# A change to a kernel

A Trainium2 kernel in Tile. Each change is traced through the code before it is run; then its result is given, and at the end why.

## The inputs

The reference program's inputs, by name, type and shape:

~~~text
x: float32 [8, 128, 512]
itok_B_2_6: int32 [8]
itok_B_3_7: int32 [8]
itok_Bx16_0_63: int32 [8, 16]
itok_B_207_1644: int32 [8]
itok_B_0_7: int32 [8]
L0_cond_W_gate: float32 [1376, 512]
L0_cond_W_up: float32 [1376, 512]
L0_cond_W_down: float32 [512, 1376]
L0_cond_A_gate: float32 [1, 16, 16, 512]
L0_cond_B_gate: float32 [1, 16, 1376, 16]
L0_cond_A_up: float32 [1, 16, 16, 512]
L0_cond_B_up: float32 [1, 16, 1376, 16]
L0_cond_A_down: float32 [1, 16, 16, 1376]
L0_cond_B_down: float32 [1, 16, 512, 16]
L0_ffn_base_W: float32 [512, 512]
L0_ffn_router_W: float32 [8, 512]
L0_ffn_lora_A: float32 [8, 512, 16]
L0_ffn_lora_B: float32 [8, 16, 512]
L1_cond_A: float32 [8, 512, 16]
L1_cond_B: float32 [8, 16, 512]
L1_ffn_A: float32 [8, 16, 512]
L1_ffn_B: float32 [8, 512, 16]
L1_ffn_Wr: float32 [8, 512]
L1_ffn_br: float32 [8]
L2_cond_Wq: float32 [4096, 512]
L2_cond_Wk: float32 [1024, 512]
L2_cond_Wv: float32 [1024, 512]
L2_cond_Wo: float32 [512, 4096]
L2_cond_q_norm_w: float32 [128]
L2_cond_k_norm_w: float32 [128]
L2_cond_k_cache: float32 [64, 32, 8, 128]
L2_cond_v_cache: float32 [64, 32, 8, 128]
L2_ffn_W: float32 [512, 512]
L2_ffn_b: float32 [512]
L2_ffn_A: float32 [512, 32]
L2_ffn_Bmat: float32 [32, 512]
L2_ffn_LiMEs: float32 [8, 32]
L3_cond_W: float32 [512, 512]
L3_cond_Wr: float32 [8, 512]
L3_cond_A: float32 [8, 16, 512]
L3_cond_B: float32 [8, 512, 16]
L3_ffn_A_w: float32 [512, 512]
L3_ffn_B_w: float32 [512, 512]
L3_ffn_Wq_w: float32 [16, 512]
L3_ffn_keys: float32 [64, 16]
~~~

## The kernel

This version passes the check below. Parts that the changes do not touch are left out, as marked.

~~~python
import itertools
import math
from contextlib import ExitStack
from types import SimpleNamespace
import concourse.bass as bass
import concourse.tile as tile
from concourse import bass_isa, mybir
from concourse._compat import with_exitstack
F32 = mybir.dt.float32
I32 = mybir.dt.int32
AF = mybir.ActivationFunctionType
ALU = mybir.AluOpType
AX = mybir.AxisListType
PSUM = bass.MemoryType.PSUM
P = 128
NB = 8
NT = NB * P
D = 512
DC = D // P
TG = NT // 512
FF = 1376
NF = (FF + P - 1) // P
HQ, HK, HD = 32, 8, 128
L = 512
LK = L + P
NQ = 8
GK = HK // NQ
REP = HQ // HK
GQ = GK * REP
NEG = -1e30
BIG = 3e38
EPS_RMS = 1e-6
# ... lines 33 to 40 left out
def forward(ctx: ExitStack, tc: tile.TileContext, a: dict, out: bass.AP):
    nc = tc.nc
    pe, act, dve, pool, sp = nc.tensor, nc.scalar, nc.vector, nc.gpsimd, nc.sync
    def mm(o, lhsT, rhs, start, stop):
        pe.matmul(o, lhsT, rhs, start=start, stop=stop)
    const = ctx.enter_context(tc.tile_pool(name="const", bufs=1))
    xpool = ctx.enter_context(tc.tile_pool(name="xpool", bufs=1))
    ypool = ctx.enter_context(tc.tile_pool(name="ypool", bufs=1))
# ... lines 49 to 57 left out
    st = cg.enter_context(tc.tile_pool(name="st", bufs=2))
# ... lines 59 to 74 left out
    eps = const.tile([P, 1], F32, tag="eps", name="eps")
# ... lines 76 to 154 left out
        for qd in range(NQ):
# ... lines 156 to 171 left out
    HB = NB // TG
    def experts(tag, wmr, topk, mult, bias, wB, base, yT, evac, mid_of=None, width=136):
# ... lines 174 to 179 left out
        def mids(g, bank):
            m = sm.tile([P, HB, width], F32, tag="mid", name=f"mid_{tag}_{g}")
            for j in range(HB // 2):
                ps = bank([P, 2, width], f"midp_{tag}_{g}_{j}")
                for i in range(2):
                    t0 = (g * HB + 2 * j + i) * P
# ... lines 186 to 260 left out
    with c0:
# ... lines 262 to 269 left out
        idle = psp.tile([P, NT // 4], F32, tag="mm", name="idle")
# ... lines 271 to 275 left out
        def transposed(t, n, name, tag=None):
            k = (n + P - 1) // P
            r = w0.tile([P, k, P], F32, tag=tag or name, name=name)
            for q in range(0, k, 4):
                m = min(4, k - q)
                ps = psp.tile([P, 4, P], F32, tag="mm", name=f"{name}_{q}")
                full = [i for i in range(m) if (q + i + 1) * P <= n]
# ... lines 283 to 292 left out
        def slot(j):
            return slice(j * 32, (j + 1) * 32)
        def mmq(o, lhsT, rhs, start, stop):
            pe.matmul(o, lhsT, rhs, start=start, stop=stop, skip_group_check=True)
        def bank(name):
            return psp.tile([P, 2, NT // 4], F32, tag="mm", name=name)
# ... lines 299 to 330 left out
        xs = ypool.tile([P, TG, 4, 2, NT // 4], F32, tag="y", name="xs0")
# ... lines 332 to 349 left out
        def gates_by_seven(f, A):
# ... lines 351 to 358 left out
            B = []
            for g in range(TG):
# ... lines 361 to 373 left out
                B.append((one, two, six, p1, u, b21, b22, t4))
# ... lines 375 to 378 left out
            for (W, t), at in (((Bg, tgm), ((0, 0), (1, 1))), ((Bu, tum), ((2, 0), (1, 0)))):
                for g in range(TG):
                    for i, (k, h_) in enumerate(at):
                        j = 2 * g + i
                        mmq(B[g][k][:, h_], W[slot(j), fs], t[slot(j), :], False, True)
# ... lines 384 to 392 left out
        def lora_gates(f, banks):
            fw = min(P, FF - f * P)
            fs = slice(f * P, f * P + fw)
            for k, (B, t) in enumerate(((Bg, tgm), (Bu, tum))):
                for j in range(4):
                    mmq(banks[j][:fw, k, :], B[slot(j), fs], t[slot(j), :], False, True)
            for j in range(4):
                sg = st.tile([P, NT // 4], F32, tag=f"g{1 + j % 2}{j // 2}", name=f"sg_{f}_{j}", bufs=1)
                act.activation(sg[:fw], banks[j][:fw, 0, :], AF.Silu)
                dve.tensor_tensor(h[:fw, f, quarter(j)], sg[:fw], banks[j][:fw, 1, :], ALU.mult)
        NH = NF // 2
        wd = []
        for k in range(2):
# ... lines 406 to 411 left out
            last = FF - (NF - 1) * P
            sp.dma_start(t[:last, NF - 1, :], a["WdT"][(NF - 1) * P : FF, os_])
            wd.append(t)
# ... lines 415 to 435 left out
        kept = tc.keep_in_program_order
        with tc.issue_after(rows_known.ins):
            for g in range(TG):
                token_sums(g)
            A = weight_sums(1, second, dve)
# ... lines 441 to 443 left out
        for f in range(1, NF):
            after = f + 1 < NF and weight_sums(f + 1, gate_weights(f + 1))
            gates_by_seven(f, A)
            A = after
            for i in itertools.islice(angles, 3 * (f > 1)):
                kept(i)
            if f == NF // 2:
                AW = [down_weights(0, wop.tile([P, 3, NH, P], F32, tag="os", name="wds_0"))]
        cg.close()
        st = c0.enter_context(tc.tile_pool(name="st2", bufs=2, reuse_waits="tile"))
        wb1 = load_small(w0, "wb1", [P, D], a["wb1"], tag="Au")
        w11 = const.tile([P, 136], F32, tag="w11", name="w11")
        def ranks_to_ranks(wb1T):
            ps = psp.tile([P, 136], F32, tag="mm", name="w11p")
            for c in range(DC):
                mm(ps, wb1T[:, c, :], wmr1[:, c, :], c == 0, c == DC - 1)
            act.copy(w11, ps)
        tdm = w0.tile([P, NT // 4], F32, tag="tdm", name="tdm")
        def lora_down(AdT):
            ps = bank("td")
            for f in range(NF):
                fw = min(P, FF - f * P)
                for j in range(4):
                    mmq(ps[slot(j), 0, :], AdT[:fw, f, slot(j)], h[:fw, f, quarter(j)], f == 0, f == NF - 1)
            pair_masked(tdm, ps[:, 0, :])
        class Down:
            def __init__(self, g, k):
                self.g, self.k = g, k
                self.even, self.odd = (bank(f"dn_{g}_{k}_{j}") for j in range(2))
                self.p1, self.u = (
                    st.tile([P, NT // 4], F32, tag=n, name=f"{n}_dn_{g}_{k}") for n in ("dp", "du")
# ... lines 475 to 477 left out
            def into(self, o, l, r, start=False):
                for f in range(NH):
                    mmq(o, l[:, f, :], r[:, f, :], start and f == 0, False)
            def begin(self):
                a11, b11 = AW[self.k][0], HB_[self.g][0]
                self.into(self.even[:, 0], a11, b11, True)
                kept(act.copy(self.p1, self.even[:, 0]))
            def go_on(self):
# ... lines 486 to 497 left out
                last = FF - 2 * NH * P
                for (i, j), ps in self.c.items():
                    mmq(ps, wd[self.k][:last, 2 * NH, i * P : (i + 1) * P],
                        h[:last, 2 * NH, quarter(2 * self.g + j)], False, False)
            def lora(self):
                for (i, j), ps in self.c.items():
                    o, q = 2 * self.k + i, 2 * self.g + j
                    mmq(ps, Bd[slot(q), o * P : (o + 1) * P], tdm[slot(q), :], False, True)
            def out(self):
                for (i, j), ps in self.c.items():
                    y = y0[:, 2 * self.k + i, quarter(2 * self.g + j)]
                    if (i, j) == (0, 0):
                        act.copy(y, ps)
# ... lines 511 to 513 left out
            return psp.tile(shape, F32, tag="mm", name=name)
        HB_ = []
        downs = [Down(0, k) for k in range(2)]
        def meanwhile(blocks):
            HB_.append(blocks)
# ... lines 519 to 521 left out
            AW.append(down_weights(1, st.tile([P, 3, NH, P], F32, tag="wds", name="wds_1", bufs=1)))
# ... lines 523 to 525 left out
        h_sums(0, ypool.tile([P, 3, NH, NT // 4], F32, tag="y", name="hs_0"), meanwhile)
        for d in downs:
            d.go_on()
        h_sums(1, st.tile([P, 3, NH, NT // 4], F32, tag="hs", name="hs_1", bufs=1), HB_.append)
        y0 = ypool.tile([P, DC, NT], F32, tag="y", name="y0")
# ... lines 531 to 549 left out
    with psa:
# ... lines 551 to 557 left out
        att = attention(tc, a, x, ident, lens, kvrow, part, ww, wop, ypool, sums, rot, eps, ps_, c2, chunks, mm)
        l1 = att.scratch([P, DC * P + NT], "l1")
        wa1 = l1[:, 0 : DC * P].rearrange("p (c r) -> p c r", c=DC)
        sp.dma_start(wa1, chunks(a["wa1"]))
        t1 = l1[:, DC * P : DC * P + NT]
# ... lines 563 to 568 left out
        mids1, route1, mix1, outs1 = experts(
            "l1", None, None, 16.0, br.unsqueeze(1).to_broadcast([P, NB, 8]), wB1, None, None, add_to_x,
# ... lines 571 to 592 left out
        kept = nc.dram_tensor("kept_x", (P, DC, NT), F32, kind="Internal").ap()
# ... lines 594 to 596 left out
        late = cl.enter_context(tc.tile_pool(name="late", bufs=1, side="right"))
        def bank(tag, shape, name):
            return ps_.tile(shape, F32, tag=tag, name=name, bufs=2 if tag == "av" else 3)
        end = ending(
            tc, a, out, x, ident, bias3, experts, late,
# ... lines 602 to 604 left out
        y2 = att.run(late, end, bank)
        c2.close()
        c3 = ExitStack()
        w3 = c3.enter_context(tc.tile_pool(name="w3", bufs=1, reuse_waits="tile"))
# ... lines 609 to 625 left out
        end.layer3(lambda tag, shape, name: psp.tile(shape, F32, tag="mm", name=name), sums_checked)
    cl.close()
    redo = nc.values_load(redo_i[0:1, 0:1], min_val=0, max_val=1)
    with tc.If(redo > 0):
        sp.dma_start(x, kept)
        y2 = attention_any(tc, a, x, ident, lens, kvrow, part, ww, wop, ypool, eps, rows, chunks, mm)
        with ExitStack() as c3:
            late = c3.enter_context(tc.tile_pool(name="late_a", bufs=1, side="right"))
            w3 = c3.enter_context(tc.tile_pool(name="w3_a", bufs=1))
# ... lines 635 to 637 left out
                return psp.tile(shape, F32, tag="mm", name=name)
            end = ending(
                tc, a, out, x, ident, bias3, experts, late,
# ... lines 641 to 650 left out
def attention(tc, a, x, ident, lens, kvrow, part, ww, wop, ypool, sums, rot, eps, psa, c2, chunks, mm):
    nc = tc.nc
    pe, act, dve, pool, sp = nc.tensor, nc.scalar, nc.vector, nc.gpsimd, nc.sync
    NC = LK // P
    NP = NB // 2
# ... lines 656 to 660 left out
    hide = ap.tile([P, NB, 4], F32, tag="hide", name="hide")
    dve.tensor_tensor(
        hide,
        kpos.unsqueeze(1).to_broadcast([P, NB, 4]),
        lens.unsqueeze(2).to_broadcast([P, NB, 4]),
        ALU.is_ge,
    )
    dve.tensor_scalar(hide, hide, NEG, None, ALU.mult)
    tabs = {}
    for m in ("k", "q"):
        ws = ap.tile([P, NB, HD], F32, tag="ts" + m, name="ts" + m)
        wx = ap.tile([P, NB, HD], F32, tag="tx" + m, name="tx" + m)
        for dst, w, tr in ((ws, straight[m], "cos"), (wx, crossed[m], "sin")):
            for i in range(2):
                h = slice(i * 64, (i + 1) * 64)
                pool.tensor_tensor(
                    dst[:, :, h], w[:, h].unsqueeze(1).to_broadcast([P, NB, 64]), trig[tr], ALU.mult
# ... lines 678 to 680 left out
    for k in range(4):
        vals.append(ap.tile([P, NC, HD], F32, tag=f"vals{k}", name=f"vals{k}"))
# ... lines 683 to 685 left out
    wk = c2.enter_context(tc.tile_pool(name="wk", bufs=2))
    kc = a["k_cache"].rearrange("g s (q h) d -> (g s q) (h d)", q=NQ)
    vc = a["v_cache"].rearrange("g s (q h) d -> (g s q) (h d)", q=NQ)
    steps = [(qd, p) for qd in range(NQ) for p in range(NP)]
    S = {n: {} for n in range(len(steps))}
# ... lines 691 to 698 stand in the diff
    HW = REP * HD // 2
    def blocks(dst_pool, tag, name, n):
        raw = dst_pool.tile([P, 4, 2 * n], F32, tag=tag + "7", name=name)
        sums_ = dst_pool.tile([P, 4, 2, n], F32, tag=tag + "s", name=name + "_s")
        b11, b12, b21, b22 = (raw[:, 2 * i : 2 * i + 2, j * n : (j + 1) * n] for i in range(2) for j in range(2))
# ... lines 704 to 709 left out
    def weights(qd):
        W[qd] = w = blocks(ww, "q", f"q7_{qd}", KW)
# ... lines 712 to 718 left out
    def gather(n, what):
        qd, p = steps[n]
        t = []
        for j in range(2):
# ... lines 723 to 732 left out
            t.append(d)
        S[n][what + "c"] = t
    def combine(t, a11, a12, a21, a22):
        s1, s2, s3, s4 = (t[:, k] for k in range(4))
        for o, l, r, op in (
            (s1, a21, a22, ALU.add), (s2, s1, a11, ALU.subtract),
            (s3, a11, a21, ALU.subtract), (s4, a12, s2, ALU.subtract),
# ... lines 740 to 749 stand in the diff
        n = u.shape[2]
        def into(o, l, r, start):
            for c in range(2):
                pe.matmul(
                    o, l[:, c, :], r[:, c, :], start=start and c == 0, stop=c == 1, skip_group_check=True
                )
        one = psa.tile([P, n], F32, tag="mm", name=f"{name}_one", bufs=3)
        p6, p5, fresh = two()
        six = psa.tile([P, n], F32, tag="mm", name=f"{name}_six", bufs=3)
        into(one, a11, b11, True)
        act.copy(u[:, 0], one)
# ... lines 761 to 766 left out
        between()
        into(one, a12, b21, False)
        c11(one)
        into(p5, s4, b22, False)
        c12(p5, u[:, 1])
        into(six, a22, t4, False)
        c21(six, u[:, 1])
        out2(u[:, 1])
        out4(u[:, 2])
    def nothing(_):
        pass
    def project(n):
        q = wk.tile([P, 2, REP, HD], F32, tag="q", name=f"q_{n}", bufs=1)
        k = wk.tile([P, 2, 1, HD], F32, tag="k", name=f"k_{n}", bufs=1)
        def places(j, i):
            heads = q[:, j, 2 * i : 2 * i + 2, :].rearrange("p h d -> p (h d)")
            if i:
                return (heads, slice(0, HW)), (vals[n % 2 * 2 + j][:, 4, :], slice(HW, KW))
            return (heads, slice(HD, KW)), (k[:, j, 0, :], slice(0, HD))
        def put(j, i):
            def f(ps, u):
                for to, at in places(j, i):
                    dve.tensor_tensor(to, ps[:, at], u[:, at], ALU.add)
            return f
        def copied(ps):
            for to, at in places(0, 0):
                act.copy(to, ps[:, at])
        def two():
            p6 = psa.tile([P, KW], F32, tag="st", name=f"q_six_{n}", bufs=3)
            return p6, psa.tile([P, KW], F32, tag="mm", name=f"q_five_{n}", bufs=3), True
        seven(
            S[n]["A"], W[steps[n][0]].B, f"q_{n}",
            wk.tile([P, 3, KW], F32, tag="u", name=f"uq_{n}", bufs=1), two, nothing, nothing,
            copied, put(0, 1), put(1, 0), put(1, 1),
        )
        S[n].update(q=q, k=k)
    def rotate(n):
        ssq = wk.tile([P, 2, REP + 1], F32, tag="ssq", name=f"ssq_{n}")
        def crossed_terms(m, t, nh):
            full, part_ = [P, 2, nh, HD], [P, 2, nh, 64]
            ws, wx = (w[:, pair(n), :] for w in tabs[m])
            r = wk.tile(full, F32, tag="r" + m, name=f"r{m}_{n}", bufs=1)
            u = wk.tile(full, F32, tag="v" + m, name=f"v{m}_{n}", bufs=1)
            for lo, hi in ((0, 64), (64, 0)):
                kept(pool.tensor_tensor(
                    u[:, :, :, lo : lo + 64], t[:, :, :, hi : hi + 64],
                    wx[:, :, lo : lo + 64].unsqueeze(2).to_broadcast(part_), ALU.mult,
                ))
            kept(dve.tensor_tensor(r, t, ws.unsqueeze(2).to_broadcast(full), ALU.mult))
            return r, u
        def squares(m, t, nh, at):
            for j in range(2):
                for i in range(nh):
                    sq = wk.tile([P, HD], F32, tag="sq", name=f"sq{m}_{n}_{j}_{i}", bufs=1)
                    kept(act.activation(
                        sq, t[:, j, i, :], AF.Square, accum_out=ssq[:, j, at + i : at + i + 1]
                    ))
        q, k = S[n]["q"], S[n]["k"]
        S[n]["rq"] = crossed_terms("q", q, REP)
        squares("q", q, REP, 0)
        S[n]["rk"] = crossed_terms("k", k, 1)
        S[n]["rest"] = lambda: squares("k", k, 1, REP)
        S[n]["ssq"] = ssq
    def normed(n):
# ... lines 831 to 844 stand in the diff
        kT = wk.tile([P, 4, 8, 32], F32, tag="kT", name=f"kT_{n}")
# ... lines 846 to 852 stand in the diff
            ))
        kept(sp.dma_start(kT, turned[n].rearrange("b i a m d -> (b i) a m d")))
        s["kT"] = kT
    def turn(n):
        s = S[n]
        ps = psa.tile([P, 2, P], F32, tag="mm", name=f"kTn_{n}", bufs=3)
        for j in range(2):
            pe.transpose(ps[:, j, :], s["k"][:, j, 0, :], ident)
        s["kn"] = wk.tile([P, 2, P], F32, tag="kTn", name=f"kTs_{n}")
        dve.tensor_copy(s["kn"], ps)
        qT = []
        for j in range(2):
            ps = psa.tile([P, 512], F32, tag="mm", name=f"qTp_{n}_{j}", bufs=3)
            for i in range(REP):
                pe.transpose(ps[:, i * P : (i + 1) * P], s["q"][:, j, i, :], ident)
            t = wk.tile([P, REP * P], F32, tag="qT", name=f"qT_{n}_{j}", bufs=3)
            act.copy(t, ps)
            qT.append(t)
        s["qT"] = qT
    def weigh(n, j):
        s = S[n]
        b = 2 * steps[n][1] + j
        pT = wk.tile([P, NC, REP, P], F32, tag="pT", name=f"pT_{n}_{j}")
        for c in range(NC):
            ps = psa.tile([P, REP * P], F32, tag="st", name=f"st_{n}_{j}_{c}", bufs=3)
# ... lines 878 to 884 stand in the diff
        t, u = (wk.tile([P, REP * P], F32, tag=f"part{k}", name=f"part{k}_{n}_{j}", bufs=1) for k in range(2))
        c = [pT[:, k, :, :].rearrange("p i t -> p (i t)") for k in range(NC)]
        for o, l, r in ((t, c[0], c[1]), (u, c[2], c[3]), (t, t, u), (t, t, c[4])):
            kept(dve.tensor_tensor(o, l, r, ALU.add))
        S[n]["part", j] = t
    def divisors(n, j):
        t = S[n]["part", j]
        ps = psa.tile([P, P], F32, tag="mm", name=f"sum_{n}_{j}", bufs=3)
        for i in range(REP):
            pe.matmul(
                ps[32 * i : 32 * i + 32, :], ones, t[:, i * P : (i + 1) * P], start=True, stop=True,
                skip_group_check=True,
            )
        R = wk.tile([P, REP * P], F32, tag="R", name=f"R_{n}_{j}")
        r = wk.tile([P, P], F32, tag="r", name=f"r_{n}_{j}", bufs=1)
        kept(dve.reciprocal(r, ps))
        for i in range(REP):
            kept(dve.tensor_copy(R[0:32, i * P : (i + 1) * P], r[32 * i : 32 * i + 32, :]))
        for i in range(1, 4):
            kept(sp.dma_start(R[32 * i : 32 * i + 32, :], R[0:32, :]))
        kept(sp.dma_start(sums[2 * n + j : 2 * n + j + 1, :], R[0:1, :]))
        S[n]["R", j] = R
    def mix(n, j, pT):
        if "oT" not in S[n]:
            S[n]["oT"] = late[0].tile([P, 2, REP, P], F32, tag="oT", name=f"oT_{n}")
        v = vals[n % 2 * 2 + j]
        ps = psa.tile([P, REP * P], F32, tag="av", name=f"av_{n}_{j}")
        for c in range(NC):
            mm(ps, v[:, c, :], pT[:, c, :, :].rearrange("p i t -> p (i t)"), c == 0, c == NC - 1)
        kept(dve.tensor_tensor(S[n]["oT"][:, j].rearrange("p i t -> p (i t)"), ps, S[n]["R", j], ALU.mult))
    def outputs(n):
        oT = S[n]["oT"]
        S[n]["oA"] = combine(
            late[0].tile([P, 4, 2, P], F32, tag="os", name=f"os_{n}"),
            *(oT[:, j, 2 * h : 2 * h + 2, :] for j in range(2) for h in range(2)),
        )
    def leave(n, between=lambda: None):
        qd, p = steps[n]
        A = S[n]["oA"]
        y2 = Y[0]
        def y(j, i):
            return y2[:, 2 * p + j, i * HW : (i + 1) * HW]
        def put(j, i):
            return lambda ps, u=None: dve.tensor_tensor(y(j, i), ps, y(j, i), ALU.add)
        def to_last(u):
            kept(pool.tensor_tensor(y(1, 1), u, y(1, 1), ALU.add))
        def to_middle(u):
            t = y2[:, 2 * p : 2 * p + 2, :].rearrange("p j d -> p (j d)")[:, HW : 3 * HW]
            t = t.rearrange("p (k d) -> p k d", k=2)
            kept(pool.tensor_tensor(t, t, u.unsqueeze(1).to_broadcast([P, 2, HW]), ALU.add))
        def two():
            t = psa.tile([P, 2, HW], F32, tag="mm", name=f"wo_two_{n}", bufs=3)
            return t[:, 0], t[:, 1], False
        seven(
            A, WO[qd].B, f"wo_{n}", wk.tile([P, 3, HW], F32, tag="u", name=f"uo_{n}", bufs=1), two, to_middle, to_last,
            put(0, 0), put(0, 1), put(1, 0), put(1, 1), between,
        )
    Y = []
    def scratch(shape, name):
        return wk.tile(shape, F32, tag="pT", name=name)
    late = []
    def begin():
# ... lines 947 to 959 stand in the diff
        late.append(pool_)
        y2 = ypool.tile([P, NB, D], F32, tag="y", name="y2")
        Y.append(y2)
        pool.memset(y2, 0.0)
# ... lines 964 to 966 left out
        running.append(True)
        end.prepare(bank)
        tokens(2)
        WO[0].factors()
        last = None
# ... lines 972 to 985 stand in the diff
                leave(n - 1, lambda: rotate(after))
            elif last:
                leave(n - 1)
            if after:
                if n + 2 == len(steps):
                    end.load_w2()
                    end.load_aw()
                    end.shifted()
                normed(after)
                gather(after, "v")
                if n + 2 < len(steps):
                    if steps[n + 2][1] == 0:
                        weights(steps[n + 2][0])
                    else:
                        tokens(n + 2)
            if last and p == 0:
                out_weights(qd)
# ... lines 1003 to 1009 stand in the diff
                gather(n + 2, "k")
                if steps[n + 2][1] == 0 and n:
                    W[steps[n + 2][0]].factors()
                    tokens(n + 2)
            if n and p == 0:
                WO[qd].factors()
            if qd == NQ - 1 and p:
                for j in range(2):
                    end.turn(y2, 2 * (p - 1) + j, bank)
# ... lines 1019 to 1024 stand in the diff
        leave(n)
        return y2
    return SimpleNamespace(begin=begin, first=first, run=run, scratch=scratch)
def rotary(tc, rp, tp, lens, part, rows, kept):
# ... lines 1029 to 1040 left out
    def steps():
        yield dve.tensor_scalar(pos, lens, part, None, ALU.add)
        yield dve.tensor_tensor(
            ang, pos.unsqueeze(2).to_broadcast(shape), freq.unsqueeze(1).to_broadcast(shape), ALU.mult
# ... lines 1045 to 1057 left out
        for n, scale in (("q", 1.0 / math.sqrt(HD)), ("k", 1.0)):
            w, wx = norms[n], crossed[n]
            yield dve.tensor_scalar(straight[n], w, scale, None, ALU.mult)
            yield dve.tensor_scalar(wx[:, 0:64], w[:, 64:128], -scale, None, ALU.mult)
            yield dve.tensor_scalar(wx[:, 64:128], w[:, 0:64], scale, None, ALU.mult)
    def last():
        for n in trig:
            kept(act.activation(trig[n], red[n], AF.Sin))
    return (trig, straight, crossed), steps(), last
def attention_any(tc, a, x, ident, lens, kvrow, part, ww, wop, ypool, eps, rows, chunks, mm):
# ... lines 1068 to 1070 left out
    with ExitStack() as c2:
        rp = c2.enter_context(tc.tile_pool(name="rp", bufs=1))
        psa = c2.enter_context(tc.tile_pool(name="psa", bufs=2, space=PSUM))
        with tc.tile_pool(name="ra", bufs=1) as tp:
            (trig, straight, crossed), angles, last = rotary(tc, rp, tp, lens, part, rows, lambda i: i)
            for _ in angles:
                pass
            last()
        kpos = rp.tile([P, LK], F32, tag="kpos", name="kpos")
        with tc.tile_pool(name="kpos_i", bufs=1) as tp:
# ... lines 1081 to 1085 left out
        wk = c2.enter_context(tc.tile_pool(name="wk", bufs=2))
        kvrow = kvrow["v"]
        kc = a["k_cache"].rearrange("g s (q h) d -> (g s q) (h d)", q=NQ)
        vc = a["v_cache"].rearrange("g s (q h) d -> (g s q) (h d)", q=NQ)
        def rope(src, n, nh, tabs, tag):
            s4 = src.rearrange("p (h d) -> p h d", d=HD)
            ws, wx = tabs
            t = wk.tile([P, nh, HD], F32, tag="ra" + n, name=f"ra_{tag}")
            u = wk.tile([P, nh, HD], F32, tag="rb" + n, name=f"rb_{tag}")
            dve.tensor_tensor(t, s4, ws.unsqueeze(1).to_broadcast([P, nh, HD]), ALU.mult)
            for lo, hi in ((0, 64), (64, 0)):
                pool.tensor_tensor(
                    u[:, :, lo : lo + 64],
                    s4[:, :, hi : hi + 64],
                    wx[:, lo : lo + 64].unsqueeze(1).to_broadcast([P, nh, 64]),
# ... lines 1101 to 1104 left out
        W = {}
        def weights(qd):
# ... lines 1107 to 1111 left out
            for g in range(GK):
# ... lines 1113 to 1115 left out
                wq.append(t)
            W[qd] = (wkv, wq)
        def out_weights(qd):
            wo = []
            for g in range(GK):
# ... lines 1121 to 1123 left out
                wo.append(t)
# ... lines 1125 to 1135 left out
        def project(qd, b):
            wkv, wq = W[qd]
# ... lines 1138 to 1142 left out
            for n in ("q", "k"):
                ws = wk.tile([P, HD], F32, tag="ts" + n, name=f"ts{n}_{id_}")
                wx = wk.tile([P, HD], F32, tag="tx" + n, name=f"tx{n}_{id_}")
                for dst, w, tr in ((ws, straight[n], "cos"), (wx, crossed[n], "sin")):
                    pool.tensor_tensor(
                        dst.rearrange("p (i j) -> p i j", i=2),
                        w.rearrange("p (i j) -> p i j", i=2),
                        trig[tr][:, b, :].unsqueeze(1).to_broadcast([P, 2, 64]),
# ... lines 1151 to 1153 left out
            mask = wk.tile([P, LK], F32, tag="mask", name=f"mask_{id_}")
            dve.tensor_scalar(mask, kpos, lens[:, b : b + 1], NEG, ALU.is_ge, ALU.mult)
            ssq = wk.tile([P, GQ + GK], F32, tag="ssq", name=f"ssq_{id_}")
            def squares(ps, nh, at, tag):
                sq = wk.tile([P, nh, HD], F32, tag="sq", name=f"sq_{tag}", bufs=1)
                act.activation(sq, ps.rearrange("p (h d) -> p h d", d=HD), AF.Square)
                dve.tensor_reduce(ssq[:, at : at + nh], sq, AX.X, ALU.add)
            ps = psa.tile([P, 512], F32, tag="mm", name=f"kv_{id_}")
            for c in range(DC):
                mm(ps[:, 0 : 2 * nk], x[:, c, tok], wkv[:, c, :], c == 0, c == DC - 1)
            kv = wk.tile([P, 2 * nk], F32, tag="kv", name=f"kvs_{id_}")
            act.copy(kv, ps[:, 0 : 2 * nk])
            squares(kv[:, 0:nk], GK, GQ, f"k_{id_}")
            qs = []
            for g in range(GK):
                ps = psa.tile([P, 512], F32, tag="mm", name=f"q_{id_}_{g}")
                for c in range(DC):
                    mm(ps, x[:, c, tok], wq[g][:, c, :], c == 0, c == DC - 1)
                t = wk.tile([P, REP * HD], F32, tag="qraw", name=f"qs_{id_}_{g}")
                act.copy(t, ps)
                squares(t, REP, g * REP, f"q_{id_}_{g}")
                qs.append(t)
            rs = wk.tile([P, GQ + GK], F32, tag="rs", name=f"rs_{id_}")
            act.activation(rs, ssq, AF.Sqrt, bias=eps, scale=1.0 / HD)
            dve.reciprocal(rs, rs)
            nrs = wk.tile([P, GQ], F32, tag="nrs", name=f"nrs_{id_}")
            dve.tensor_scalar(nrs, rs[:, 0:GQ], -1.0, None, ALU.mult)
            k1 = wk.tile([P, nk], F32, tag="k1", name=f"k1_{id_}")
            dve.tensor_tensor(
                k1.rearrange("p (h d) -> p h d", d=HD),
                kv[:, 0:nk].rearrange("p (h d) -> p h d", d=HD),
                rs[:, GQ : GQ + GK].unsqueeze(2).to_broadcast([P, GK, HD]),
# ... lines 1186 to 1189 left out
            return dict(id=id_, qs=qs, k=k2, kn=kn, vn=vn, kv=kv, mask=mask, nrs=nrs)
        def turn(s):
            id_ = s["id"]
            kT = wk.tile([P, GK, LK], F32, tag="kT", name=f"kT_{id_}")
            ps = psa.tile([P, GK, P], F32, tag="mm", name=f"kTn_{id_}")
# ... lines 1195 to 1198 left out
            for g in range(GK):
                ps = psa.tile([P, 512], F32, tag="mm", name=f"kTc_{id_}_{g}")
# ... lines 1201 to 1203 left out
                ps = psa.tile([P, 512], F32, tag="mm", name=f"qTp_{id_}_{g}")
                for i in range(REP):
                    pe.transpose(ps[:, i * P : (i + 1) * P], s["qs"][g][:, i, :], ident)
                t = wk.tile([P, REP * P], F32, tag="qT", name=f"qT_{id_}_{g}", bufs=4)
                act.copy(t, ps)
                qT.append(t)
# ... lines 1210 to 1216 left out
        def softmax(s, g, i, sc, pT, id_):
            neg = wk.tile([P, LK], F32, tag="neg", name=f"neg_{id_}")
            least = wk.tile([P, 1], F32, tag="least", name=f"least_{id_}", bufs=4)
# ... lines 1220 to 1223 left out
            tot = wk.tile([P, 1], F32, tag="tot", name=f"tot_{id_}", bufs=4)
            act.activation(neg, neg, AF.Exp, bias=least, scale=-1.0, accum_out=tot)
            dve.reciprocal(tot, tot)
# ... lines 1227 to 1230 left out
            if i % 2:
                act.copy(pT[:, :, i, :], src)
            else:
                dve.tensor_copy(pT[:, :, i, :], src)
        def mix(s, qd, b, g, pT, id_):
            ps = psa.tile([P, 512], F32, tag="mm", name=f"av_{id_}")
# ... lines 1237 to 1240 left out
            oT = wk.tile([P, REP * P], F32, tag="oT", name=f"oT_{id_}", bufs=1)
            act.copy(oT, ps)
            ps = psa.tile([P, 512], F32, tag="mm", name=f"wo_{id_}")
# ... lines 1244 to 1258 left out
        steps = [(qd, b) for qd in range(NQ) for b in range(NB)]
        WO = {}
        def prepare(n):
            qd, b = steps[n]
            if b == 0:
                weights(qd)
            return project(qd, b)
        s = prepare(0)
        turn(s)
        for n, (qd, b) in enumerate(steps):
            more = n + 1 < len(steps)
            for g in range(GK):
                pT = wk.tile([P, LK // P, REP, P], F32, tag="pT", name=f"pT_{qd}_{b}_{g}", bufs=1)
                for i in range(REP):
                    sc = scores(s, g, i, f"{qd}_{b}_{g}_{i}")
                    queue.append((s, qd, b, g, i, sc, pT))
                    drain(LAG)
                    at = g * REP + i
                    if b == 0 and at == LAG:
                        WO[qd] = out_weights(qd)
                    if more and at == LAG:
                        later = prepare(n + 1)
                    if more and at == GQ - 2:
# ... lines 1282 to 1286 left out
def ending(tc, a, out, x, ident, bias3, experts, early, tile_of_w2, tile_of_aw, chunks, mm):
# ... lines 1288 to 1290 left out
    NA = NT // 2 // P
    HB = NB // TG
# ... lines 1293 to 1295 left out
    def slot(j):
        return slice(j * 32, (j + 1) * 32)
    def mmq(o, lhsT, rhs, start, stop):
        return pe.matmul(o, lhsT, rhs, start=start, stop=stop, skip_group_check=True)
    def small(name, shape, src):
        t = early.tile(shape, F32, tag=name, name=name)
# ... lines 1302 to 1308 stand in the diff
    bcol = small("bcol", [P, DC], a["b2c"])
    WH = early.tile([P, DC, 16], F32, tag="WH", name="WH")
    sp.dma_start(WH[:, :, 0:8], chunks(a["W2T"])[:, :, 0:8])
    b16 = early.tile([P, 16], F32, tag="b16", name="b16")
    pool.memset(b16, 0.0)
    sp.dma_start(b16[:, 0:8], a["b8"].partition_broadcast(P))
    zq = early.tile([P, TG, P], F32, tag="zq", name="zq")
    hd = early.tile([P, NA, 16], F32, tag="hd", name="hd")
    def prepare(bank):
        pt = bank("mm", [P, D], "A2Tp")
        for c in range(DC):
            pe.transpose(pt[:32, c * P : (c + 1) * P], A2[:, c, :], ident)
        A2T = early.tile([32, D], F32, tag="oT", name="A2T")
        act.copy(A2T, pt[:32])
        ps = bank("mm", [P, DC, 8], "alp")
        for c in range(DC):
            mm(ps[:, c, :], A2T[:, c * P : (c + 1) * P], LiT, True, True)
        act.copy(WH[:, :, 8:16], ps)
    W = {}
    def load_w2():
        W["2"] = tile_of_w2([P, DC, D], "WT2")
        sp.dma_start(W["2"], chunks(a["W2T"]))
    def load_aw():
# ... lines 1332 to 1354 stand in the diff
    H = {}
    def shifted():
        for g in range(TG):
            pool.tensor_tensor(
                x[:, :, half(g)], x[:, :, half(g)], bcol.unsqueeze(2).to_broadcast([P, DC, 512]), ALU.add
            )
    def product(b, tag, bank):
        ps = bank(tag, [P, DC, P], f"h_{b}")
# ... lines 1363 to 1369 stand in the diff
    sm = early
    Z = {}
    def routing():
        n8 = [P, NA, 8]
# ... lines 1374 to 1382 left out
        dve.tensor_scalar(top, top, EPS_RMS, 2.0, ALU.max, ALU.mult)
        dve.reciprocal(top, top)
# ... lines 1385 to 1387 left out
        def over8(t):
            return t.unsqueeze(2).to_broadcast(n8)
# ... lines 1390 to 1396 left out
        dve.reciprocal(s, s)
# ... lines 1398 to 1402 left out
        dve.tensor_tensor(m, p, first[:, :, 1:2].to_broadcast(n8), ALU.subtract)
        act.activation(m, m, AF.Exp, scale=-2.0)
        dve.tensor_scalar(m, m, 1.0, None, ALU.add)
        dve.reciprocal(m, m)
# ... lines 1407 to 1410 left out
        dve.reciprocal(s2, s2)
        dve.tensor_tensor(p, p, over8(s2), ALU.mult)
        Z["p"] = p
    def gains(bank):
# ... lines 1415 to 1419 left out
        act.copy(pT, pt[:8].rearrange("p i t -> p (i t)"))
        pm = bank("mm", [P, TG, 64], "pmix")
        for g in range(TG):
            for j in range(HB):
                b = g * HB + j
                mmq(pm[slot(j), g, :], Li, pT[:, b * 64 : (b + 1) * 64], g == 0, True)
        zp = L3.w3.tile([P, TG, P], F32, tag="zp", name="zp")
        dve.scalar_tensor_tensor(
# ... lines 1428 to 1430 left out
            pm.unsqueeze(3).to_broadcast([P, TG, 64, 2]),
# ... lines 1432 to 1435 left out
    def delta(g):
        zp, Bm = Z["zp"], L3.Bm
        for o in range(DC):
            for j in range(HB):
                mmq(H[g * HB + j][:, o, :], Bm[slot(j), o * P : (o + 1) * P], zp[slot(j), g, :], False, True)
# ... lines 1441 to 1444 left out
    def open3(w3, ex_sm):
# ... lines 1446 to 1451 left out
        for j in range(4):
            sp.dma_start(L3.Bm[slot(j), :], a["Bmat"])
# ... lines 1454 to 1460 left out
        L3.steps = experts("l3", L3.wmr, "logits", 2.0, bias3, None, None, x, None, width=WR)
        L3.zgT = w3.tile([P, DC, NT], F32, tag="zgT", name="zgT")
    def copied(shape, name, ps, dst=None):
        t = L3.w3.tile(shape, F32, tag=name, name=name) if dst is None else dst
        act.copy(t, ps)
        return t
    def weights_turned(bank):
        L3.W = L3.w3.tile([P, DC, D], F32, tag="W3", name="W3")
        for o in range(DC):
# ... lines 1470 to 1472 left out
            copied(None, None, ps.rearrange("p c d -> p (c d)"), L3.W[:, o, :])
        ps = bank("mm", [P, DC, P], "wB3p")
        for o in range(DC):
            pe.transpose(ps[:, o, :], L3.wB[:, o * P : (o + 1) * P], ident)
        L3.wBT = copied([P, DC, P], "wB3T", ps)
        ps = bank("mm", [P, D], "wq3p")
        for o in range(DC):
            pe.transpose(ps[:16, o * P : (o + 1) * P], L3.wq[:, o, :], ident)
        L3.wqT = copied([16, D], "wq3T", ps[:16])
    def fold_scores(bank):
        ps = bank("mm", [P, DC, NE], "kwp")
        for o in range(DC):
            mm(ps[:, o, :], L3.wqT[:, o * P : (o + 1) * P], L3.keysT, True, True)
        kw = copied([P, DC, NE], "kw3", ps)
        ps = bank("mm", [P, DC, NE], "fkp")
        for d in range(DC):
            for o in range(DC):
                mm(ps[:, d, :], L3.W[:, o, d * P : (d + 1) * P], kw[:, o, :], o == 0, o == DC - 1)
        copied(None, None, ps, L3.wmr[:, :, 136:WR])
        ps = bank("mm", [P, NE], "gkp")
        for o in range(DC):
            mm(ps, L3.wBT[:, o, :], kw[:, o, :], o == 0, o == DC - 1)
        L3.GK = copied([P, NE], "gk3", ps)
    def fold_ranks(bank):
        L3.F = L3.w3.tile([P, DC, D], F32, tag="F3", name="F3")
        for d in range(DC):
            ps = bank("mm", [P, D], f"fp_{d}")
            for o in range(DC):
                mm(ps, L3.W[:, o, d * P : (d + 1) * P], W["a"][:, o, :], o == 0, o == DC - 1)
            copied(None, None, ps, L3.F[:, d, :])
        ps = bank("mm", [P, D], "gp")
        for o in range(DC):
            mm(ps, L3.wBT[:, o, :], W["a"][:, o, :], o == 0, o == DC - 1)
        L3.G = copied([P, D], "g3", ps)
    gates = {}
    def scores(g, bank):
        M, T = L3.steps[4:]
        w3 = L3.w3
        n64 = [P, HB, NE]
        ps = bank("mm", n64, f"sc3_{g}")
# ... lines 1513 to 1526 left out
        dve.tensor_tensor(gate, sc, top[:, :, 0:1].to_broadcast(n64), ALU.subtract)
# ... lines 1528 to 1533 left out
        dve.reciprocal(s, s)
        dve.tensor_tensor(gate, gate, s.unsqueeze(2).to_broadcast(n64), ALU.mult)
        gates[g] = gate
    G3 = {}
    def ranks(g, bank):
        T = L3.steps[5]
        for i in range(HB):
# ... lines 1541 to 1546 left out
            dve.tensor_tensor(
                zg.rearrange("p (e r) -> p e r", r=NR),
                ps.rearrange("p (e r) -> p e r", r=NR),
                gates[g][:, i, :].unsqueeze(2).to_broadcast([P, NE, NR]),
# ... lines 1551 to 1553 left out
    def turned(g, bank):
        for i in range(HB):
# ... lines 1556 to 1559 left out
            act.copy(L3.zgT[:, :, b * P : (b + 1) * P], ps)
    def last(g, bank):
# ... lines 1562 to 1584 left out
    def layer3(bank, between=lambda: None):
        mids, route, mix = L3.steps[:3]
# ... lines 1587 to 1601 left out
        between()
        last(0, bank)
        ranks(1, bank)
        turned(1, bank)
        last(1, bank)
# ... lines 1607 to 1610 left out
def arrays_of(i):
# ... lines 1612 to 1614 left out
    h["xT"] = i["x"].reshape(NT, D).T
# ... lines 1616 to 1627 left out
    def mid_and_router(A, router):
        return np.concatenate([A, router.T], axis=1)
# ... lines 1630 to 1642 left out
    h["A2"], h["Bmat"] = i["L2_ffn_A"], i["L2_ffn_Bmat"]
# ... lines 1644 to 1652 left out
def kernel(**inputs):
# ... lines 1654 to 1661 left out
    out = nc.dram_tensor("out_0", (D, NT), F32, kind="ExternalOutput").ap()
# ... lines 1663 to 1666 left out
~~~

## The check

Each version is built for the chip and then run in the instruction-level simulator with its race detector on. The run must end, and the outputs must be finite and agree with the reference within bounds. A version can fail by a data race, a semaphore race, a deadlock, NaN or inf, wrong values, a read of memory that it has not written, or a refusal by the build. The simulator fills memory that was never written with NaN and refuses most reads of bytes that still belong to an earlier tile. Tile gives a tile its slot at its first write; tiles of one tag take their slots in the order in which the code first writes them, while other ready work may be reordered; a deadlock over slots is found when the kernel is built.

## Change 1, to the kernel above

~~~diff
--- before.py
+++ after.py
@@ -691,8 +691,8 @@
     turned = nc.dram_tensor("turned", (len(steps), 4, 32, 4, 8, 32), F32, kind="Internal").ap()
     W, WO = {}, {}
     running = []
-    def kept(i):
-        return tc.keep_in_program_order(i) if running or i.ins.engine == pool.engine else i
+    def kept(i, always=False):
+        return tc.keep_in_program_order(i) if always or running or i.ins.engine == pool.engine else i
     def pair(n):
         p = steps[n][1]
         return slice(2 * p, 2 * p + 2)
@@ -740,10 +740,20 @@
         ):
             kept(dve.tensor_tensor(o, l, r, op))
         return a11, a12, a22, s1, s2, s3, s4
+    kept_sums = {}
     def tokens(n):
-        b = 2 * steps[n][1]
+        qd, p = steps[n]
+        b = 2 * p
+        if 0 < qd < NQ - 1 and p in kept_sums:
+            S[n]["A"] = kept_sums[p]
+            return
         parts = [x[:, 2 * h : 2 * h + 2, (b + j) * P : (b + j + 1) * P] for j in range(2) for h in range(2)]
-        S[n]["A"] = combine(wk.tile([P, 4, 2, P], F32, tag="xs", name=f"xs_{n}", bufs=1), *parts)
+        if 0 < qd < NQ - 1:
+            if not kept_sums:
+                late.append(late[0].tile([P, NP, 4, 2, P], F32, tag="yT", name="xs_all"))
+            S[n]["A"] = kept_sums[p] = combine(late[1][:, p], *parts)
+        else:
+            S[n]["A"] = combine(wk.tile([P, 4, 2, P], F32, tag="xs", name=f"xs_{n}", bufs=1), *parts)
     def seven(A, B, name, u, two, out2, out4, c11, c12, c21, c22, between=lambda: None):
         a11, a12, a22, s1, s2, s3, s4 = A
         b11, b21, b22, t1, t2, t3, t4 = B
@@ -831,14 +841,15 @@
         s = S[n]
         s["rest"]()
         rs = wk.tile([P, 2, REP + 1], F32, tag="rs", name=f"rs_{n}")
-        kept(act.activation(rs, s["ssq"], AF.Sqrt, bias=eps, scale=1.0 / HD))
-        for r, u in (s["rk"], s["rq"]):
+        for m in "kq":
+            r, u = s["r" + m]
             kept(dve.tensor_tensor(r, r, u, ALU.add))
-        kept(dve.reciprocal(rs, rs))
-        for m, at, nh in (("k", REP, 1), ("q", 0, REP)):
-            r = s["r" + m][0]
-            dve.tensor_tensor(r, r, rs[:, :, at : at + nh].unsqueeze(3).to_broadcast([P, 2, nh, HD]), ALU.mult)
             s[m] = r
+        kept(dve.tensor_scalar(rs, s["ssq"], 1.0 / HD, EPS_RMS, ALU.mult, ALU.add))
+        kept(pool.tensor_single_scalar(rs, rs, -0.5, ALU.pow))
+        full = [P, 2, REP, HD]
+        kept(dve.tensor_tensor(s["q"], s["q"], rs[:, :, 0:REP].unsqueeze(3).to_broadcast(full), ALU.mult))
+        s["rs"] = rs
     def turn_cached(n):
         s = S[n]
         t = wk.tile([P, 4, 8, 32], F32, tag="kt", name=f"kt_{n}", bufs=1)
@@ -846,7 +857,7 @@
         for j in range(2):
             kept(dve.transpose(
                 t[:, :, 4 * j : 4 * j + 4, :], s["kc"][j].rearrange("p c (b d) -> p b c d", b=4)
-            ))
+            ), True)
         for q in range(4):
             kept(sp.dma_start(
                 turned[n, :, :, q].rearrange("b i m d -> i b m d"), t[32 * q : 32 * q + 32]
@@ -878,7 +889,10 @@
             mm(ps, s["kT"][:, c, 4 * j : 4 * j + 4, :] if c < 4 else s["kn"][:, j, :], s["qT"][j], True, True)
             act.activation(
                 pT[:, c, :, :].rearrange("p i t -> p (i t)"), ps, AF.Exp,
-                bias=hide[:, b, c : c + 1] if c < 4 else 0.0,
+                **(
+                    dict(bias=hide[:, b, c : c + 1]) if c < 4
+                    else dict(bias=0.0, scale=s["rs"][:, j, REP : REP + 1])
+                ),
             )
         return pT
     def added(n, j, pT):
@@ -947,13 +961,14 @@
         weights(0)
         out_weights(0)
         gather(0, "k")
-        turn_cached(0)
         gather(0, "v")
         gather(1, "k")
         W[0].factors()
     def first(n):
         tokens(n)
         project(n)
+        if n == 0:
+            turn_cached(n)
         rotate(n)
         normed(n)
     def run(pool_, end, bank):
@@ -972,14 +987,15 @@
         for n, (qd, p) in enumerate(steps):
             after = n + 1 if 0 < n < len(steps) - 1 else None
             pT = weigh(n, 0)
+            if last:
+                divisors(n - 1, 1)
             added(n, 0, pT)
             if last:
                 mix(n - 1, 1, last)
-            divisors(n, 0)
-            if last:
                 outputs(n - 1)
             if after:
                 project(after)
+            divisors(n, 0)
             if n + 1 < len(steps):
                 turn_cached(n + 1)
             if after:
@@ -1003,7 +1019,6 @@
             last = weigh(n, 1)
             added(n, 1, last)
             mix(n, 0, pT)
-            divisors(n, 1)
             if n + 1 < len(steps):
                 turn(n + 1)
             if n + 2 < len(steps):
@@ -1019,6 +1034,7 @@
             if n + 2 == len(steps):
                 end.low(0, bank)
                 end.anchors(0, bank)
+        divisors(n, 1)
         mix(n, 1, last)
         outputs(n)
         end.product(0, "st", bank)
@@ -1302,7 +1318,7 @@
         sp.dma_start(t, src)
         return t
     L3 = SimpleNamespace()
-    yT = early.tile([P, DC, NT], F32, tag="yT", name="y2T")
+    Y2T = []
     A2 = small("A2", [P, DC, 32], chunks(a["A2"]))
     LiT = small("LiT", [32, 8], a["LiT"])
     Li = small("Li", [8, 32], a["Li"])
@@ -1332,23 +1348,25 @@
         W["a"] = tile_of_aw([P, DC, D], "AwT")
         sp.dma_start(W["a"], chunks(a["AwT"]))
     def turn(y2, b, bank):
+        if not Y2T:
+            Y2T.append(early.tile([P, DC, NT], F32, tag="yT", name="y2T"))
         ps = bank("mm", [P, DC, P], f"y2T_{b}")
         for c in range(DC):
             pe.transpose(ps[:, c, :], y2[:, b, c * P : (c + 1) * P], ident)
-        (act.copy if b % 2 else dve.tensor_copy)(yT[:, :, b * P : (b + 1) * P], ps)
+        (act.copy if b % 2 else dve.tensor_copy)(Y2T[0][:, :, b * P : (b + 1) * P], ps)
     def low(g, bank):
         ps = bank("mm", [P, P], f"z2_{g}")
         for c in range(DC):
             for j in range(HB):
                 b = g * HB + j
-                mmq(ps[slot(j), :], A2[:, c, :], yT[:, c, b * P : (b + 1) * P], c == 0, c == DC - 1)
+                mmq(ps[slot(j), :], A2[:, c, :], Y2T[0][:, c, b * P : (b + 1) * P], c == 0, c == DC - 1)
         dve.tensor_copy(zq[:, g, :], ps)
     def anchors(g, bank):
         ps = bank("mm", [P, 2, 16], f"hd_{g}")
         for i in range(2):
             t0 = (2 * g + i) * 2 * P
             for c in range(DC):
-                mm(ps[:, i, :], yT[:, c, t0 + 1 : t0 + 2 * P : 2], WH[:, c, :], c == 0, c == DC - 1)
+                mm(ps[:, i, :], Y2T[0][:, c, t0 + 1 : t0 + 2 * P : 2], WH[:, c, :], c == 0, c == DC - 1)
         dve.tensor_tensor(
             hd[:, 2 * g : 2 * g + 2, :], ps, b16.unsqueeze(1).to_broadcast([P, 2, 16]), ALU.add
         )
@@ -1363,7 +1381,7 @@
         for o in range(DC):
             for c in range(DC):
                 mmq(
-                    ps[:, o, :], W["2"][:, c, o * P : (o + 1) * P], yT[:, c, b * P : (b + 1) * P],
+                    ps[:, o, :], W["2"][:, c, o * P : (o + 1) * P], Y2T[0][:, c, b * P : (b + 1) * P],
                     o == 0 and c == 0, False,
                 )
         H[b] = ps
~~~

### Trace

1. The diff in order.
   - `kept` gains `always`, which forces `tc.keep_in_program_order`.
   - `tokens` caches the sums of x per p for qd 1 to 6 in `xs_all`, pool `late[0]`, tag `yT`, shape [P, 4, 4, 2, 128].
   - `normed` replaces Sqrt and reciprocal by multiply-add on DVE and a `pow` of -0.5 on pool. It scales only q and stores `s["rs"]`.
   - `turn_cached` passes `True` for its transposes.
   - `weigh` gives `scale=s["rs"][:, j, REP : REP + 1]` for c == 4.
   - `begin` loses `turn_cached(0)`; `first(0)` gains it after `project`.
   - `run` moves both `divisors` calls (tags `mm`, `R`, `r`).
   - `ending` makes `y2T` at the first `turn` instead of at the start.

2. Cached sums, first trips. `steps` has 32 entries, with qd = n // 4 and p = n % 4. `tokens(2)` and `tokens(3)` have qd 0 and use tag `xs`. `tokens(4)` comes in iteration n=2, through `steps[n + 2][1] == 0 and n`. By then `late.append(pool_)` has run, so `late[0]` exists, and the first call appends `xs_all` as `late[1]`. Does `late[1]` mean something else? The printed code appends only `pool_` before it; a few lines of `run` are not shown. `if not kept_sums` is tested before the assignment, so one tile is made. `combine` writes `t[:, k]` of `late[1][:, p]`, which is [P, 4, 2, 128], the same form as the `xs` tile.

3. Cached sums, middle and last. n=4..7 write p=0..3. `tokens(8)` has p=0 in the dictionary and returns with `S[8]["A"]` set. Are the values still right? The sums and the raw views depend on x; the printed write to x inside the run is `end.shifted()` at n=30. `tokens(31)` runs at n=29, and `project(31)` stands before `shifted()` in iteration 30. The last cached use is `project(27)` in iteration 26. `tokens(28)` to `tokens(31)` go back to `xs`, whose previous reader is `project(3)` in iteration 2. The values hold.

4. Sharing of tag `yT`. Sizes: 4·4·2·128 = 4096 floats, and DC·NT = 4·1024 = 4096 floats, so the slot stays 16 KiB. The pool passed as `late` to `ending` is also the one passed to `att.run`, and it has bufs=1. `y2T` is first written by `end.turn`, under `qd == NQ - 1 and p`, that is n=29. The last read of `xs_all` is in iteration 26. Could the DVE or ACT copy in `turn` wait for a release that lies behind it? The release needs the PE reads of `project(27)`, which depend on nothing from iteration 29. All printed uses read `Y2T[0]`, and each `ending` call has its own list, so the second path with pool `late_a` makes its own tile.

5. Algebra of the norm. Old: rs = 1/sqrt(ssq/HD + eps). New: (ssq/128 + 1e-6)^-0.5, equal in fp32 to rounding. For q the multiply survives as `s["q"] * rs[:, :, 0:REP]`, with shape [P, 2, 4, 128], after `s[m] = r`. For k the multiply goes. Is it restored in the right dimension? In `weigh` the stationary operand is `s["kn"][:, j, :]`, 128 feature rows by 128 keys, so output partitions are keys. The scale column rs[:, j, 4] holds the key's factor on the same partition, because `kn` is the transpose of `s["k"][:, j, 0, :]`. The Trainium skill's ScalarE page says ACTIVATE computes func(scale·in + bias), with scale as a per-partition pointer operand, and bias is 0 here, so exp(rs·q·k) results. Cached chunks c < 4 keep their bias and no scale.

6. Operands of the new ops. `tensor_scalar` has two fp32 immediates on SBUF. The pool op reads and writes SBUF only, so the ban on PSUM for GpSimd is not touched. The Trainium skill does not say whether `pow` is offered on that engine; this stays a remaining risk. All ten columns of `ssq` per partition are written: q at 0..3 and k at 4 for both j, with `s["rest"]()` called first. The sum plus eps is positive, so no NaN arises from the power.

7. Lifetime of `rs`. It now lives until `weigh(n, 1)`. Tag `rs` has bufs=2 by the `wk` default. In iteration n, `normed(n+1)` writes the second slot between `weigh(n,0)` and `weigh(n,1)`. `rs_{n+2}` is written in iteration n+1, after `weigh(n,1)` in the code. First trips: `rs_0`, `rs_1`, then `rs_2` in iteration 1, after the last read of `rs_0` in iteration 0. Two slots suffice.

8. Engine order in `normed`: the adds on DVE wait for pool's cross products, then DVE makes rs, pool raises it, DVE scales q. Does a kept chain turn back? Pool's `pow` comes after `to_middle`, `to_last` and the cross products and before `gather(after, "v")`; DVE's order is the code's order too. Every wait points to an earlier line.

9. `divisors`. `divisors(n-1, 1)` reads part0 of (n-1, 1) and stands before `added(n, 0)`, which rewrites that bufs=1 tag. `divisors(n, 0)` stands after `project(after)` and before `added(n, 1)`. `mix(n-1,1)` follows the first and `mix(n,0)` the second, so each R is made before its reader. At n=0 `last` is None and no call is made; (0,1) is then done at n=1, and (31,1) after the loop, before `mix(n, 1, last)`. R has two slots: R_{n,0} takes the slot freed by `mix(n-1,0)`.

10. PSUM `mm`, three banks. `project` takes one, five and six; `sum_{n}_0` is the next first write and takes the bank of `one`, freed by `copied`. The DVE additions of `project` are not kept and lie earlier, so the reciprocal does not precede them by force. No cycle.

11. Move of `turn_cached(0)`. `gather(1, "k")` now stands before the transposes that read `kc` of step 0. If the gather tag holds one generation, the gather on pool waits for transposes written later. Pool instructions are kept, so work behind it waits as well. Do the transposes need that work? Their data come from `gather(0, "k")` and their output tag `kt` is empty. `kept(..., True)` passes them to `tc.keep_in_program_order`; before `running`, `project`'s DVE additions are plain and `combine`'s are not kept. No printed dependency closes a cycle. The gather's bufs and the body of `factors` are left out, so this cannot be settled fully.

12. Weighing. No printed line yields a wrong value, a stale read or an unordered access. The riskiest new access is `y2T` taking the slot of `xs_all`, closed by `if 0 < qd < NQ - 1` with `if qd == NQ - 1 and p`. The residual risks are a slot cycle around `gather(1, "k")` and the legality of `pow`. The forecast is a pass.

Verdict before the run: it passes the check (chance of passing: 72 in 100).

### Result

The version was refused by the build.

~~~text
AssertionError: tensor_scalar on nc.gpsimd: op0=pow and op1=bypass must each be one of bypass, add, subtract, mult, max, min, is_equal, is_gt, is_ge, is_le, is_lt, the Pool engine's TENSOR_SCALAR op set (neuron-cc: NCC_IXCG966 "Instruction engine check failed (Pool)"; a bit-vector op pair is a Vector-engine-only form there, NCC_IBIR766). not_equal and the bit-vector ops run on nc.vector.tensor_scalar; divide, pow, mod and abs_max on neither engine's tensor_scalar
  line 1682, in kernel: forward(tc, a, out)
  line 590, in forward: att.first(0)
  line 973, in first: normed(n)
  line 849, in normed: kept(pool.tensor_single_scalar(rs, rs, -0.5, ALU.pow))
~~~

## Trying a fix

The message refuses op0=pow on the Pool engine: line 849 in `normed`, reached at build through `att.first(0)`, calls `pool.tensor_single_scalar(rs, rs, -0.5, ALU.pow)`. Step 6 left this legality open. Change 1 added the line in place of Sqrt and reciprocal. The message also bars pow from the `tensor_scalar` of the Vector engine, so moving the call to `dve` cures nothing. No other printed line uses pow. A repair has to supply (ssq/HD + eps)^-0.5 in `rs` before the scaling of q and the Exp scale for k. The multiply-add already leaves ssq/HD + eps there; Sqrt on `act` and `dve.reciprocal`, both used before the change, finish it. Only the refused line is replaced, so the deferred k factor, cached sums and moved calls stay.

~~~diff
--- before.py
+++ after.py
@@ -847,5 +847,6 @@
             s[m] = r
         kept(dve.tensor_scalar(rs, s["ssq"], 1.0 / HD, EPS_RMS, ALU.mult, ALU.add))
-        kept(pool.tensor_single_scalar(rs, rs, -0.5, ALU.pow))
+        kept(act.activation(rs, rs, AF.Sqrt))
+        kept(dve.reciprocal(rs, rs))
         full = [P, 2, REP, HD]
         kept(dve.tensor_tensor(s["q"], s["q"], rs[:, :, 0:REP].unsqueeze(3).to_broadcast(full), ALU.mult))
~~~

Sqrt and reciprocal build elsewhere in the kernel, and 1/sqrt of the positive sum equals the refused power. The new chain is DVE, ACT, DVE on one tile: every wait points to an earlier line, and no slot or byte is added. The build stopped inside `first(0)`, so later faults may be hidden: a slot cycle around `gather(1, "k")`, or the new slot orders in `run`. Those left-out bodies carry most of the risk; a pass is likelier. Chance of passing: 77 in 100.

The patched version passed the check.

The run confirms that the refused op was the only fault this check finds; the patched version was not run on a chip. The patch cures the fault for the check. It gives up the part of the change that took the root off `act`: a Sqrt and a `dve.reciprocal` stand again in `normed`. The deferred k factor, cached sums and moved calls stay. No other printed line needs mending.

## Why change 1 failed

The deciding rule comes from the build's message: an op given to an engine's `tensor_scalar` form has to be in the set accepted for that engine, and `pool.tensor_single_scalar` is built as that form. Before the change these lines were protected because the root was a Sqrt activation on `act` and the inverse a `dve.reciprocal`; neither asks for a power op. No slot, ordering or value plays a part in the refusal.

On a chip. The build refuses this version, so no program exists and nothing reaches a chip.

The trace in hindsight. Step 6 named the deciding point and left it open as a remaining risk. It checked that the operands are in SBUF and that the sum is positive, but did not settle whether the op is legal on the engine. Step 12 went wrong in its weighing: it listed the legality of `pow` as a residual risk and still forecast a pass.

The printed diff showed a cue: `ALU.pow` is new here, put in place of a Sqrt activation and a `reciprocal`. The printed Pool arithmetic of the kernel uses `ALU.mult` and `ALU.add`, and no printed line elsewhere uses `pow`. That is a cue and not the rule, which the message states.

Step 12's other risk, a slot cycle around `gather(1, "k")`, did not come about: the patched version keeps `begin` and `first` as the change wrote them, and it passed. The counts in steps 2, 4 and 6 hold: 32 steps, 4096 floats for both `yT` tiles, and ten columns of `ssq`. Step 5's algebra of the k factor also holds, since the patched version keeps the scale in `weigh`.

To carry over. When a change gives an op to an engine's `tensor_scalar` form, also through a call such as `tensor_single_scalar`, check that op against the op set the builder accepts for that engine. Here `pow` is refused on Pool and, by the message, is in neither engine's `tensor_scalar`.
